# Per-token attention denominators: fp32 weights in a single buffer, summed by two 64×64 matmuls on the diagonal of the PE array

A Trainium2 kernel in raw Bass, reviewed for correctness before it was run.

## The reference

~~~python
import numpy as np
import jax
import jax.numpy as jnp
def _softmax(x, axis=-1):
    return jax.nn.softmax(x, axis=axis)
def _gelu(x):
    return jax.nn.gelu(x, approximate=True)
def _silu(x):
    return jax.nn.silu(x)
def _sigmoid(x):
    return jax.nn.sigmoid(x)
def _layernorm(x, axis=-1, eps=1e-05):
    m = jnp.mean(x, axis=axis, keepdims=True)
    v = jnp.var(x, axis=axis, keepdims=True)
    return (x - m) / jnp.sqrt(v + eps)
def _scatter_add(tgt, idx, src, axis=0):
    return tgt.at[idx].add(src)
def _segment_sum(src, seg, n):
    return jax.ops.segment_sum(src, seg, n)
kernel_name = 'mk_decoder_postln_d1_seqx_r4_cb35d7'
def setup_inputs(seed: int=0):
    np.random.seed(seed)
    _w = jnp.asarray
    def _rec_inputs():
        import jax
        import jax.numpy as jnp
        _rk = jax.random.key(seed)
        x = -9.806e-05 + 1 * jax.random.normal(jax.random.fold_in(_rk, 1), (4, 1024, 256), jnp.float32)
        _lenS = 1024 - jax.random.randint(jax.random.fold_in(_rk, 7), (4,), 0, max(1, 1024 // 4) + 1, jnp.int32)
        _lenS2 = 64 - jax.random.randint(jax.random.fold_in(_rk, 8), (4,), 0, max(1, 64 // 4) + 1, jnp.int32)
        _ctx_1024P = jax.random.normal(jax.random.fold_in(_rk, 11), (4, 16, 256), jnp.float32)
        _ctx_1024c = jax.random.dirichlet(jax.random.fold_in(_rk, 511), 0.3 * jnp.ones((16,), jnp.float32), (4, 64))
        _ctx_1024t = jnp.einsum('bsk,bkd->bsd', _ctx_1024c, _ctx_1024P)
        _ctx_1024t = _ctx_1024t * jax.lax.rsqrt(jnp.mean(jnp.square(_ctx_1024t)) + 1e-12) * 0.953939
        ctx_1024 = -1.52775e-05 + 0.999936 * (_ctx_1024t + 0.3 * jax.random.normal(jax.random.fold_in(_rk, 611), (4, 64, 256), jnp.float32))
        return (x, ctx_1024)
    x, ctx_1024 = _rec_inputs()
    def _L0_attn_setup():
        import jax, jax.numpy as jnp
        import numpy as np
        LN_EPS = 1e-05
        def _forward(x, W_in, conv_w, conv_b, a_param, W_out, ln_w, ln_b):
            B, T, D = x.shape
            K = conv_w.shape[-1]
            proj = jnp.einsum('btd,ed->bte', x, W_in)
            gate, val = (proj[..., :D], proj[..., D:])
            g = jax.nn.sigmoid(gate)
            v = jax.lax.conv_general_dilated(val.transpose(0, 2, 1), conv_w, window_strides=(1,), padding=[(K // 2, K // 2)], feature_group_count=D, dimension_numbers=('NCH', 'OIH', 'NCH'))
            v = (v + conv_b[None, :, None]).transpose(0, 2, 1)
            a = jnp.tanh(a_param)
            gv = g * v
            def step(h, u):
                h = a * h + u
                return (h, h)
            h0 = jnp.zeros((B, D), dtype=x.dtype)
            _, y = jax.lax.scan(step, h0, gv.transpose(1, 0, 2))
            y = y.transpose(1, 0, 2)
            res = x + jnp.einsum('btd,ed->bte', y, W_out)
            mu = jnp.mean(res, axis=-1, keepdims=True)
            var = jnp.mean(jnp.square(res - mu), axis=-1, keepdims=True)
            return (res - mu) * jax.lax.rsqrt(var + LN_EPS) * ln_w + ln_b
        key = jax.random.key(seed)
        ks = jax.random.split(key, 6)
        B, T, D, K = (8, 512, 256, 5)
        x = jax.random.normal(ks[0], (B, T, D), dtype=jnp.float32)
        W_in = jax.random.normal(ks[1], (2 * D, D), dtype=jnp.float32) * (1.0 / np.sqrt(D))
        conv_w = jax.random.normal(ks[2], (D, 1, K), dtype=jnp.float32) * (1.0 / np.sqrt(K))
        conv_b = jax.random.normal(ks[3], (D,), dtype=jnp.float32) * 0.1
        a_param = jax.random.normal(ks[4], (D,), dtype=jnp.float32)
        W_out = jax.random.normal(ks[5], (D, D), dtype=jnp.float32) * (1.0 / np.sqrt(D))
        ln_w = jnp.ones((D,), dtype=jnp.float32)
        ln_b = jnp.zeros((D,), dtype=jnp.float32)
        return {'x': x, 'W_in': W_in, 'conv_w': conv_w, 'conv_b': conv_b, 'a_param': a_param, 'W_out': W_out, 'ln_w': ln_w, 'ln_b': ln_b}
    _L0_attn_all = _L0_attn_setup()
    _L0_attn_in = {k: v for k, v in _L0_attn_all.items() if k in ('W_in', 'conv_w', 'conv_b', 'a_param', 'W_out', 'ln_w', 'ln_b')}
    del _L0_attn_all
    def _L0_xattn_setup():
        import jax, jax.numpy as jnp
        import numpy as np
        D = 256
        NUM_ITERS = 3
        EPS = 1e-06
        SCALE = D ** (-0.5)
        def rmsnorm(x, w, eps=EPS):
            return x * jax.lax.rsqrt(jnp.mean(x * x, axis=-1, keepdims=True) + eps) * w
        def gru_cell(x, h, wih, whh, bih, bhh):
            gx = x @ wih.T + bih
            gh = h @ whh.T + bhh
            xr, xz, xn = jnp.split(gx, 3, axis=-1)
            hr, hz, hn = jnp.split(gh, 3, axis=-1)
            r = jax.nn.sigmoid(xr + hr)
            z = jax.nn.sigmoid(xz + hz)
            n = jnp.tanh(xn + r * hn)
            return (1.0 - z) * n + z * h
        key = jax.random.key(seed)
        ks = jax.random.split(key, 8)
        B, K, M, d = (8, 64, 1024, D)
        w_std = d ** (-0.5)
        return {'slots': jax.random.normal(ks[0], (B, K, d), jnp.float32), 'P': jax.random.normal(ks[1], (B, M, d), jnp.float32), 'Wq': jax.random.normal(ks[2], (d, d), jnp.float32) * w_std, 'Wk': jax.random.normal(ks[3], (d, d), jnp.float32) * w_std, 'Wv': jax.random.normal(ks[4], (d, d), jnp.float32) * w_std, 'gru_wih': jax.random.normal(ks[5], (3 * d, d), jnp.float32) * w_std, 'gru_whh': jax.random.normal(ks[6], (3 * d, d), jnp.float32) * w_std, 'gru_bih': jnp.zeros((3 * d,), jnp.float32), 'gru_bhh': jnp.zeros((3 * d,), jnp.float32), 'slot_norm_w': jnp.ones((d,), jnp.float32), 'input_norm_w': jnp.ones((d,), jnp.float32)}
    _L0_xattn_all = _L0_xattn_setup()
    _L0_xattn_in = {k: v for k, v in _L0_xattn_all.items() if k in ('Wq', 'Wk', 'Wv', 'gru_wih', 'gru_whh', 'gru_bih', 'gru_bhh', 'slot_norm_w', 'input_norm_w')}
    del _L0_xattn_all
    def _L0_ffn_setup():
        import jax, jax.numpy as jnp
        import numpy as np
        B, S, H, E = (2, 2048, 256, 8)
        SCALE = 0.5
        key = jax.random.key(seed)
        k1, k2 = jax.random.split(key)
        x = jax.random.normal(k1, (B, S, H), dtype=jnp.float32)
        gate_w = jax.random.normal(k2, (E, H), dtype=jnp.float32) * 0.02
        coeff = SCALE * (1.0 + 0.05 * jnp.arange(E, dtype=jnp.float32))
        expert_w = coeff[:, None, None] * jnp.eye(H, dtype=jnp.float32)
        return {'x': x, 'gate_w': gate_w, 'expert_w': expert_w}
    _L0_ffn_all = _L0_ffn_setup()
    _L0_ffn_in = {k: v for k, v in _L0_ffn_all.items() if k in ('gate_w', 'expert_w')}
    del _L0_ffn_all
    return {'x': x, 'ctx_1024': ctx_1024, 'L0_attn_W_in': _L0_attn_in['W_in'], 'L0_attn_conv_w': _L0_attn_in['conv_w'], 'L0_attn_conv_b': _L0_attn_in['conv_b'], 'L0_attn_a_param': _L0_attn_in['a_param'], 'L0_attn_W_out': _L0_attn_in['W_out'], 'L0_attn_ln_w': _L0_attn_in['ln_w'], 'L0_attn_ln_b': _L0_attn_in['ln_b'], 'L0_xattn_Wq': _L0_xattn_in['Wq'], 'L0_xattn_Wk': _L0_xattn_in['Wk'], 'L0_xattn_Wv': _L0_xattn_in['Wv'], 'L0_xattn_gru_wih': _L0_xattn_in['gru_wih'], 'L0_xattn_gru_whh': _L0_xattn_in['gru_whh'], 'L0_xattn_gru_bih': _L0_xattn_in['gru_bih'], 'L0_xattn_gru_bhh': _L0_xattn_in['gru_bhh'], 'L0_xattn_slot_norm_w': _L0_xattn_in['slot_norm_w'], 'L0_xattn_input_norm_w': _L0_xattn_in['input_norm_w'], 'L0_ffn_gate_w': _L0_ffn_in['gate_w'], 'L0_ffn_expert_w': _L0_ffn_in['expert_w']}
def reference(x, ctx_1024, L0_attn_W_in, L0_attn_conv_w, L0_attn_conv_b, L0_attn_a_param, L0_attn_W_out, L0_attn_ln_w, L0_attn_ln_b, L0_xattn_Wq, L0_xattn_Wk, L0_xattn_Wv, L0_xattn_gru_wih, L0_xattn_gru_whh, L0_xattn_gru_bih, L0_xattn_gru_bhh, L0_xattn_slot_norm_w, L0_xattn_input_norm_w, L0_ffn_gate_w, L0_ffn_expert_w):
    import jax
    import jax.numpy as jnp
    def _L0_attn_ref(x, W_in, conv_w, conv_b, a_param, W_out, ln_w, ln_b):
        import jax, jax.numpy as jnp
        import numpy as np
        LN_EPS = 1e-05
        def _forward(x, W_in, conv_w, conv_b, a_param, W_out, ln_w, ln_b):
            B, T, D = x.shape
            K = conv_w.shape[-1]
            proj = jnp.einsum('btd,ed->bte', x, W_in)
            gate, val = (proj[..., :D], proj[..., D:])
            g = jax.nn.sigmoid(gate)
            v = jax.lax.conv_general_dilated(val.transpose(0, 2, 1), conv_w, window_strides=(1,), padding=[(K // 2, K // 2)], feature_group_count=D, dimension_numbers=('NCH', 'OIH', 'NCH'))
            v = (v + conv_b[None, :, None]).transpose(0, 2, 1)
            a = jnp.tanh(a_param)
            gv = g * v
            def step(h, u):
                h = a * h + u
                return (h, h)
            h0 = jnp.zeros((B, D), dtype=x.dtype)
            _, y = jax.lax.scan(step, h0, gv.transpose(1, 0, 2))
            y = y.transpose(1, 0, 2)
            res = x + jnp.einsum('btd,ed->bte', y, W_out)
            mu = jnp.mean(res, axis=-1, keepdims=True)
            var = jnp.mean(jnp.square(res - mu), axis=-1, keepdims=True)
            return (res - mu) * jax.lax.rsqrt(var + LN_EPS) * ln_w + ln_b
        return _forward(x, W_in, conv_w, conv_b, a_param, W_out, ln_w, ln_b)
    def _L0_xattn_ref(slots, P, Wq, Wk, Wv, gru_wih, gru_whh, gru_bih, gru_bhh, slot_norm_w, input_norm_w):
        import jax, jax.numpy as jnp
        import numpy as np
        D = 256
        NUM_ITERS = 3
        EPS = 1e-06
        SCALE = D ** (-0.5)
        def rmsnorm(x, w, eps=EPS):
            return x * jax.lax.rsqrt(jnp.mean(x * x, axis=-1, keepdims=True) + eps) * w
        def gru_cell(x, h, wih, whh, bih, bhh):
            gx = x @ wih.T + bih
            gh = h @ whh.T + bhh
            xr, xz, xn = jnp.split(gx, 3, axis=-1)
            hr, hz, hn = jnp.split(gh, 3, axis=-1)
            r = jax.nn.sigmoid(xr + hr)
            z = jax.nn.sigmoid(xz + hz)
            n = jnp.tanh(xn + r * hn)
            return (1.0 - z) * n + z * h
        Pn = rmsnorm(P, input_norm_w)
        k_proj = Pn @ Wk.T
        v_proj = Pn @ Wv.T
        for _ in range(NUM_ITERS):
            sn = rmsnorm(slots, slot_norm_w)
            q_proj = sn @ Wq.T
            scores = jnp.einsum('bkd,bmd->bkm', q_proj, k_proj) * SCALE
            attn = jax.nn.softmax(scores, axis=-2)
            attn = attn / (jnp.sum(attn, axis=-1, keepdims=True) + EPS)
            updates = jnp.einsum('bkm,bmd->bkd', attn, v_proj)
            slots = gru_cell(updates, slots, gru_wih, gru_whh, gru_bih, gru_bhh)
        return slots
    def _L0_ffn_ref(x, gate_w, expert_w):
        import jax, jax.numpy as jnp
        import numpy as np
        B, S, H, E = (2, 2048, 256, 8)
        SCALE = 0.5
        scores = jnp.einsum('bsh,eh->bse', x, gate_w)
        chosen = jnp.argmax(scores, axis=-1)
        onehot = jax.nn.one_hot(chosen, gate_w.shape[0], dtype=x.dtype)
        expert_out = jnp.einsum('bsh,efh->bsef', x, expert_w)
        return x + jnp.einsum('bsef,bse->bsf', expert_out, onehot)
    x = _layernorm(x + _L0_attn_ref(x, L0_attn_W_in, L0_attn_conv_w, L0_attn_conv_b, L0_attn_a_param, L0_attn_W_out, L0_attn_ln_w, L0_attn_ln_b), axis=-1)
    x = _layernorm(x + _L0_xattn_ref(x, ctx_1024, L0_xattn_Wq, L0_xattn_Wk, L0_xattn_Wv, L0_xattn_gru_wih, L0_xattn_gru_whh, L0_xattn_gru_bih, L0_xattn_gru_bhh, L0_xattn_slot_norm_w, L0_xattn_input_norm_w), axis=-1)
    x = _layernorm(x + _L0_ffn_ref(x, L0_ffn_gate_w, L0_ffn_expert_w), axis=-1)
    return x
_drawn_inputs = setup_inputs
def setup_inputs(seed=0):
    import zlib
    import numpy as np
    out = dict(_drawn_inputs(seed))
    spreads = {'L0_attn_ln_w': (1.0, 0.2),
     'L0_attn_ln_b': (0.0, 0.1),
     'L0_xattn_gru_bih': (0.0, 0.1),
     'L0_xattn_gru_bhh': (0.0, 0.1),
     'L0_xattn_slot_norm_w': (1.0, 0.6),
     'L0_xattn_input_norm_w': (1.0, 0.2)}
    factors = {'L0_ffn_gate_w': 8.0}
    for name, (base, spread) in spreads.items():
        noise = np.random.default_rng([zlib.crc32(name.encode()), seed]).standard_normal(out[name].shape)
        drawn = base * np.exp(spread * noise) if base else spread * noise
        out[name] = jnp.asarray(drawn.astype(out[name].dtype))
    for name, factor in factors.items():
        out[name] = (out[name] * factor).astype(out[name].dtype)
    return out
~~~

## The kernel before

This version passed the check below.

Parts that the change does not touch are left out, as marked.

~~~python
from contextlib import ExitStack
import concourse.bass as bass
from concourse import mybir
ALU = mybir.AluOpType
ACT = mybir.ActivationFunctionType
F32 = mybir.dt.float32
F32R = mybir.dt.float32r
I32 = mybir.dt.int32
AX_X = mybir.AxisListType.X
P = 128
BANK = 512
EPS_LN = 1e-5
EPS_RMS = 1e-6
EPS_ATTN = 1e-6
B = 4
ITERS = 3
RSQRT_SEED = 0x5F3759DF
PASSES = ((0, 0), (1, 0), (0, 1))
def decoder_layer(nc, x, xT, ctxT, vecs, w_inT, w_outT, wq, wkT, wvT, wihT, whhT, gateT, expertT,
                  lnw, lnb, ident_in, order_in, out, x1_dram):
    TOK, D = x.shape
    M = ctxT.shape[1] // B
    T = TOK // B
    C = D // P
    J = T // BANK
    TJ = BANK // P
    NT = T // P
    G3 = wihT.shape[1]
    E = gateT.shape[1]
    K = 5
    HALO = K // 2
    V_CB, V_A, V_SN, V_IN, V_BIH, V_BHH = K, K + 1, K + 2, K + 3, K + 4, K + 7
    NV = K + 10
    STEPS = ITERS * B
    U = J * C
    SCALE = float(D) ** -0.5
    ROW = D + 2
    REGION = P + TOK
    NS = E + 1
    CW = P + NS
    NTL = TOK // P + E - 1
    TG = 3
    NG = NTL // TG
    SKIP = 65536
# ... lines 45 to 50 left out
    rows = nc.dram_tensor("sorted_rows", (E * REGION + P, ROW), F32, kind="Internal").ap()
    ew_dram = nc.dram_tensor("expert_plus", (D, E * D), F32, kind="Internal").ap()
# ... lines 53 to 55 left out
    def chunks(w):
        return w.rearrange("(c p) n -> p c n", p=P)
    root = ExitStack()
    with root:
        def space(stack, side=None):
            def sb(name, shape, dt=F32):
                return stack.enter_context(nc.sbuf_tensor(name, shape, dt, side=side))
            return sb
        def sem(name):
            return root.enter_context(nc.semaphore(name))
        sb = space(root)
        psum = root.enter_context(nc.psum_tensor("psum", [P, 8, BANK], F32))
        alias = ExitStack()
        sba = space(alias)
        early_hi = sba("early_hi", [P, C * B * T])
        early_lo = sba("early_lo", [P, C * B * T + 2 * C * HALO])
        alias.close()
        slots = [sb("slots_hi", [P, C, B, T], F32R), sb("slots_lo", [P, C, B, T], F32R)]
        sb("slots_end", [P, 2 * C * HALO])
        full = sb("slots_full", [P, C, B, T])
        gru = sb("gru", [P, 2 * B, BANK])
        vec = sb("vec", [P, C, NV])
        ident = sb("ident", [P, P])
        mean_h = [sb(f"mean_half{h}", [P, P], F32R) for h in range(2)]
        ones_h = sb("ones_halves", [P, P], F32R)
        mean_f = sb("mean_f", [P, P])
        order = sb("order", [P, E])
        epsc = sb("epsc", [P, 3])
        small = sb("small", [P, 4])
        consts_in, consts_set = sem("consts_in"), sem("consts_set")
        s_hi, s_lo, sq_done, ssum_done = sem("s_hi"), sem("s_lo"), sem("sq_done"), sem("ssum_done")
        def col(c, i):
            return vec[:, c, i:i + 1]
        def rsqrt_steps(eng, link, v, y, t, eps):
            link(eng.tensor_scalar(v, v, eps, None, ALU.add))
            link(eng.tensor_scalar(t.bitcast(I32), v.bitcast(I32), 1, None, ALU.logical_shift_right))
            link(eng.tensor_scalar(y.bitcast(I32), t.bitcast(I32), -1, RSQRT_SEED, ALU.mult, ALU.add))
            for _ in range(3):
                link(eng.tensor_tensor(t, y, y, ALU.mult))
                link(eng.scalar_tensor_tensor(out=t, in0=t, scalar=-0.5, in1=v, op0=ALU.mult, op1=ALU.mult))
                link(eng.scalar_tensor_tensor(out=y, in0=t, scalar=1.5, in1=y, op0=ALU.add, op1=ALU.mult))
        RSQRT_OPS = 12
# ... lines 98 to 114 left out
        ln_act, off1, off2 = sem("ln_act"), sem("off1"), sem("off2")
        n1_done, n2_done = sem("n1_done"), sem("n2_done")
        ms_step, rr_act, diag_done, rr_mm = sem("ms_step"), sem("rr_act"), sem("diag_done"), sem("rr_mm")
        x1_T, x1_ev, x1_hi, x1_lo = sem("x1_T"), sem("x1_ev"), sem("x1_hi"), sem("x1_lo")
        x1_rest, x1_low = sem("x1_rest"), sem("x1_low")
        x1_saved = [sem(f"x1_saved_{i}") for i in range(2)]
        cx_in, kv_in, wq_in, w2_in, w4_in = sem("cx_in"), sem("kv_in"), sem("wq_in"), sem("w2_in"), sem("w4_in")
        ctx_sq, ctx_ms, ctx_act, ctx_n = sem("ctx_sq"), sem("ctx_ms"), sem("ctx_act"), sem("ctx_n")
        kv_scaled, neg_set = sem("kv_scaled"), sem("neg_set")
        k_mm, k_ev, v_mm, v_ev = sem("k_mm"), sem("k_ev"), sem("v_mm"), sem("v_ev")
        fold_mm, fold_ev = sem("fold_mm"), sem("fold_ev")
        vp_mm, vp_hi, vp_sub, vp_lo = sem("vp_mm"), sem("vp_hi"), sem("vp_sub"), sem("vp_lo")
        wh_hi, wh_lo = sem("wh_hi"), sem("wh_lo")
        bias_set = sem("bias_set")
        score_mm, topped, exped, inverted = sem("score_mm"), sem("topped"), sem("exped"), sem("inverted")
        stack_hi, stack_lo, d_mm, d_ln, d_rd = sem("stack_hi"), sem("stack_lo"), sem("d_mm"), sem("d_ln"), sem("d_rd")
        attn_done, at_hi, at_lo = sem("attn_done"), sem("at_hi"), sem("at_lo")
        r_mm, hn_mm, xn_mm, z_mm = sem("r_mm"), sem("hn_mm"), sem("xn_mm"), sem("z_mm")
        r_act, z_act, n_act, t_dve, t2_dve = sem("r_act"), sem("z_act"), sem("n_act"), sem("t_dve"), sem("t2_dve")
        d_pool, e_dve, s_dve = sem("d_pool"), sem("e_dve"), sem("s_dve")
        ss_mm, ss_ln, rstd_done = sem("ss_mm"), sem("ss_ln"), sem("rstd_done")
        rc_set, gw_in, g_mean, g_set = (
            sem("rc_set"), sem("gw_in"), sem("g_mean"), sem("g_set"))
        x1_in3 = [sem(f"x1_in3_{r}") for r in range(2)]
        w_add, w_mid, d_dve, ew_in = sem("w_add"), sem("w_mid"), sem("d_dve"), sem("ew_in")
        corner_set, plus_out = sem("corner_set"), sem("plus_out")
        tile_mm, score_ev, row_ev, sq_ev = sem("tile_mm"), sem("score_ev"), sem("row_ev"), sem("sq_ev")
        route, rank_mm, dest_step, send_set = (
            sem("route"), sem("rank_mm"), sem("dest_step"), sem("send_set"))
        row_out = [sem(f"row_out_{g}") for g in range(5)]
        tab, base_set, more_set = sem("tab"), sem("base_set"), sem("more_set")
        gat_in = [sem(f"gat_in_{r}") for r in range(4)]
        gat_first = [sem(f"gat_first_{i}") for i in range(3)]
        turn_mm, turn_ev, y_mm, bn_done, agg = (
            sem("turn_mm"), sem("turn_ev"), sem("y_mm"), sem("bn_done"), sem("agg"))
        var_done, ln_done, rs_done, nm_done, idx_done, out_ready = (
            sem("var_done"), sem("ln_done"), sem("rs_done"), sem("nm_done"), sem("idx_done"), sem("out_ready"))
        out_saved = [sem(f"out_saved_{r}") for r in range(4)]
        late = ExitStack()
        sbl = space(late)
        rowb = sbl("row_block", [P, 3 * NT, ROW])
        x1b = sbl("x1_block", [P, 2, C, BANK])
        junk = sbl("junk", [P, D])
        hot8 = [sbl(f"hot8_{i}", [P, E, NT + 1]) for i in range(2)]
        cum8 = [sbl(f"cum8_{i}", [P, E, NT + 1]) for i in range(2)]
        hot4 = [sbl(f"hot4_{i}", [P, E, TJ + 1]) for i in range(2)]
        cum4 = [sbl(f"cum4_{i}", [P, E, TJ + 1]) for i in range(2)]
        late.close()
        over = ExitStack()
        sbo = space(over)
        sbo("before_sums", [P, 2, T])
        stack_f = sbo("stack_f", [P, T])
        over.close()
        tmp = ExitStack()
        sb4 = space(tmp)
        inv = sb4("inv", [P, T])
        sc = sb4("sc", [P, T])
        stack = [sb4(f"stack{i}", [P, T], F32R) for i in range(2)]
        sb4("row_block_end", [P, 6 * NT])
        ssb = sb4("ss_block", [P, 2 * J, BANK])
        sqb = sb4("sq_block", [P, C, BANK])
        sb4("x1_place", [P, C, BANK])
        at = [sb4(f"at{i}", [P, T], F32R) for i in range(3)]
        eyeg = sb4("eye_and_gate", [P, C, CW])
        tri = sb4("tri", [P, P])
        ones_f = sb4("ones_f", [P, P])
        tok = sb4("tok", [P, B * NT], I32)
        i_col = sb4("i_col", [P, 1])
        i_tile = sb4("i_tile", [P, NTL])
        region = sb4("region", [P, E + 1])
        reset8 = sb4("reset8", [P, E, NT + 1])
        reset4 = sb4("reset4", [P, E, TJ + 1])
        scs = sb4("token_scores", [P, B * NT, NS])
        rt = sb4("route_tmp", [P, NT, E])
        mx = sb4("mx", [P, 2, NT])
        ssq = sb4("ssq", [P, B * NT])
        dest = sb4("dest", [P, B * NT], I32)
        R_B, Z_B, HN_B, XN_B, S_B = 0, 2, 4, 5, 6
        PAIRS = ITERS * 2
        QU = 2 * U
        NB = 2 * J
        LAST = PAIRS - 1
        UL = QU * LAST
        ew = full[:, :, 0:2, :].rearrange("p c b t -> p c (b t)")
        GROUPS = ((0, NT), (NT, NT), (2 * NT, NT), (3 * NT, TJ), (3 * NT + TJ, TJ))
        NGRP = len(GROUPS)
        BANK_OF = (6, 7, 6, 7, 6, 7, 6, 7, 6, 7, 6, 6, 7, 6, 7, 6, 7, 6, 7, 7, 6, 7, 6, 7, 7, 6, 7, 6, 7, 6, 4, 5)
        BEFORE = (None, None, 0, 1, 2, 3, 4, 5, 6, 7, 8, 10, None, 11, 12, 13, 14, 15, 16, 18, None, 19, 20, 21,
                  23, None, 24, 25, 26, 27, None, None)
        DEST_BEFORE = {12: 1, 20: 3, 25: 5}
        RANK_B = (7, 6, 6, 0, 0)
        RANK_AFTER = (9, 17, 22, None, 30)
        SOON = 3
        NSOON = 5 * TG
        NE = NSOON // TG
        NLAST = NTL - NSOON
# ... lines 211 to 244 left out
        def DF(u):
            return gru[:, 6 + u % 2, :]
        def blk(j):
            return slice(j * BANK, (j + 1) * BANK)
        def seq(k, h):
# ... lines 250 to 252 left out
        def block_of(i):
            return i // J, blk(i % J)
        def pair_banks(t):
            return t[:].rearrange("p (j n) -> p j n", j=J)
        tmp.close()
        p1 = ExitStack()
        sb1 = space(p1)
        wi = sb1("w_in", [P, C, 2 * D])
        xt = sb1("x_tm", [P, NT, D])
# ... lines 262 to 272 left out
        rrs = sb1("rrs", [P, B, NT])
        ring = ExitStack()
        sbg = space(ring, "right")
        og = sbg("out_tile", [P, 4 * TG, D])
        gat = sbg("gathered", [P, 4 * TG, ROW])
# ... lines 278 to 299 left out
        HG = G3 // 2
        BM = B * M
        CT = C * T
        H_AT, L_AT = 2 * CT, 2 * CT
# ... lines 304 to 322 left out
        GB, VB, OB = 0, 2, 4
        TBS = (6, 7, 0, 1)
        MB = 2
        TAPS = K - 1
        H2 = NT // 2
        WINDOWS = ((0, 1, 1, 0), (0, 2, 2, 1), (1, 2, 0, 2), (0, 1, 3, 0), (1, 2, 0, 3), (0, 1, 4, 0), (1, 2, 0, 4))
        FIRST = (0, 1, 3, 5)
        SECOND = (1, 2, 4, 6)
        def turn_bank(i):
            return TBS[i % 4] if i < H2 * (B - 1) else TBS[i % 2]
        def value_bank(i):
            return TBS[i % 2] if i < B else VB + i % 2
        def half(h):
            return slice(h * M, (h + 1) * M)
        def cols_of(j):
            return slice(j * BANK, (j + 1) * BANK)
        def tiles(j):
            return slice(j * TJ, (j + 1) * TJ)
        with nc.Block() as block:
            @block.sync
            def _(sp):
# ... lines 344 to 356 left out
                def save(b):
                    for j in range(J):
                        sp.wait_ge(x1_ev, H2 * b + H2 // J * (j + 1))
                        sp.dma_start(x1_f[:, :, b, cols_of(j)], full[:, :, b, cols_of(j)]).then_inc(x1_saved[b // 2], 16)
                sp.dma_start(wi[:, :, D:2 * D], chunks(w_inT)[:, :, D:2 * D]).then_inc(v1_in, 16)
                sp.dma_start(xF[0][:, :, cols_of(0)], xT_v[:, :, 0, cols_of(0)]).then_inc(x_in[0], 16)
                sp.dma_start(vec[:], vecs).then_inc(vec_in, 16)
                sp.dma_start(xF[0][:, :, cols_of(1)], xT_v[:, :, 0, cols_of(1)]).then_inc(xh_in, 16)
                sp.dma_start(wi[:, :, 0:D], chunks(w_inT)[:, :, 0:D]).then_inc(g1_in, 16)
                sp.dma_start(whh_r, chunks(whhT)).then_inc(w2_in, 16)
# ... lines 367 to 397 left out
                for c in range(C):
                    sp.dma_start(corner[:, c], corners(expertT, c), allow_slow_non_contiguous=True).then_inc(gw_in, 16)
                sp.dma_start(eyeg[:, :, P:P + E], chunks(gateT)).then_inc(gw_in, 16)
                sp.dma_start(ew_dram, expertT).then_inc(plus_out, 16)
                sp.wait_ge(plus_out, 16)
                sp.wait_ge(corner_set, 1)
                for c in range(C):
                    sp.dma_start(corners(ew_dram, c), corner[:, c], allow_slow_non_contiguous=True).then_inc(plus_out, 16)
                sp.wait_ge(ss_mm, NB * (PAIRS - 2))
                sp.wait_ge(ssum_done, NB * (PAIRS - 2))
# ... lines 408 to 443 left out
            def _(act):
# ... lines 445 to 546 left out
                def spread_roots(f, bank):
                    act.wait_ge(rr_mm, f + 1)
                    if f > 0:
                        act.wait_ge(attn_done, f)
                    act.activation(pair_banks(inv), psum[:, bank:bank + J, :], ACT.Copy,
                                   scale=float(D)).then_inc(rstd_done, 1)
                def first_exponentials():
                    act.wait_ge(topped, 2)
                    act.activation(sc[:], sc[:], ACT.Exp, bias=small[:, 1:2],
                                   accum_out=small[:, 2:3]).then_inc(exped, 1)
                def first_normaliser():
                    act.wait_ge(d_mm, 1)
                    act.activation(pair_banks(inv), psum[:, MB:MB + J, :], ACT.Ln, bias=epsc[:, 1:2]).then_inc(d_ln, 1)
                    act.wait_ge(d_ln, 1)
                    act.activation(inv[:], inv[:], ACT.Exp, scale=-1.0).then_inc(d_rd, 1)
                act.wait_ge(vec_in, 16)
                act.activation(acol[:], vec[:, :, V_A], ACT.Tanh).then_inc(consts_set, 1)
                act.wait_ge(consts_set, 14)
                values(0, 0)
                values(0, 1)
# ... lines 567 to 619 left out
                def rms(f):
                    act.wait_ge(ss_mm, NB * (f - 1))
                    act.wait_ge(attn_done, f)
                    act.preload_act_table_set("natural_log_exp_and_others")
                    act.activation(pair_banks(inv), psum[:, S_B:S_B + J, :], ACT.Ln,
                                   bias=epsc[:, 0:1]).then_inc(ss_ln, 1)
                    act.wait_ge(ss_ln, f - 1)
                    act.activation(inv[:], inv[:], ACT.Exp, scale=-0.5).then_inc(rstd_done, 1)
                    act.preload_act_table_set("sigmoid_and_others")
                def exponentials(f):
                    act.wait_ge(topped, 2 * f + 2)
                    act.activation(sc[:], sc[:], ACT.Exp, bias=small[:, 1:2],
                                   accum_out=small[:, 2:3]).then_inc(exped, 1)
                def normaliser(f):
                    act.wait_ge(d_mm, f + 1)
                    act.preload_act_table_set("natural_log_exp_and_others")
                    act.activation(pair_banks(inv), psum[:, S_B:S_B + J, :], ACT.Ln,
                                   bias=epsc[:, 1:2]).then_inc(d_ln, 1)
                    act.wait_ge(d_ln, f + 1)
                    act.activation(inv[:], inv[:], ACT.Exp, scale=-1.0).then_inc(d_rd, 1)
                    act.preload_act_table_set("sigmoid_and_others")
                def r_gate(k, q):
# ... lines 642 to 658 left out
                def squares(k, m):
                    h, j = m // J, m % J
                    act.wait_ge(s_dve, QU * k + C * (m + 1))
                    act.wait_ge(ssum_done, NB * k + m)
                    act.activation(sqb[:], full[:, :, seq(k, h), blk(j)], ACT.Square).then_inc(sq_done, 1)
                def row(n):
                    act.wait_ge(score_ev, n + 1)
# ... lines 666 to 735 left out
                for k in range(1, LAST):
# ... lines 737 to 770 left out
                    if not later:
                        act.wait_ge(d_mm, PAIRS)
                        act.wait_ge(at_lo, 2 * PAIRS)
                        row(0)
# ... lines 775 to 828 left out
            def _(pool):
# ... lines 830 to 840 left out
                for h in range(2):
                    mine, other = half(h), half(1 - h)
                    pool.memset(mean_h[h][:, mine].bitcast(F32), 1.0 / D).then_inc(consts_set, 1)
                    pool.memset(mean_h[h][:, other].bitcast(F32), 0.0).then_inc(consts_set, 1)
                pool.memset(mean_f[:], 1.0 / D)
                pool.memset(val[:, :, 0:HALO], 0.0).then_inc(consts_set, 1)
                pool.memset(val[:, :, HALO + T:], 0.0).then_inc(consts_set, 1)
                pool.memset(epsc[:, 0:1], EPS_RMS).then_inc(consts_set, 1)
                pool.memset(epsc[:, 1:2], EPS_ATTN).then_inc(consts_set, 1)
                pool.memset(epsc[:, 2:3], EPS_LN).then_inc(consts_set, 1)
                pool.memset(pad[:, 0:D], 0.0).then_inc(pad_set, 1)
                pool.memset(pad[:, D:D + 1], 1.0).then_inc(pad_set, 1)
# ... lines 853 to 859 left out
                def difference(k, q):
# ... lines 861 to 865 left out
                    if u > 1:
                        pool.wait_ge(e_dve, u - 1)
                    pool.tensor_tensor(DF(u), full[:, c, seq(k, h), blk(j)], X(u), ALU.subtract).then_inc(d_pool, 1)
                def add_squares(k, m):
                    n = NB * k + m
# ... lines 871 to 903 left out
                def f32_iota(t, pattern, base, mult):
                    pool.iota(t, pattern, base=base, channel_multiplier=mult,
                              allow_small_or_imprecise_dtypes=True).then_inc(rc_set, 1)
                def count_tables():
                    pool.wait_ge(out_mm, NT * B)
# ... lines 909 to 975 left out
            def _(pe):
                def project(b, lo=0, hi=C):
                    pe.wait_ge(x_in[b % 2], 16 * (b // 2 + 1))
                    for c in range(lo, hi):
                        n = C * b + c
                        for bank, done, free, at_col in ((VB, val_mm, val_ev, D + c * P), (GB, gate_mm, gate_ev, c * P)):
                            if n == 0 and bank == GB:
                                pe.wait_ge(g1_in, 16)
                            for j in range(J):
# ... lines 985 to 988 left out
                                for k in range(C):
                                    last = pe.matmul(psum[:, bank + j, :], wi[:, k, at_col:at_col + P],
                                                     xF[b % 2][:, k, cols_of(j)], start=k == 0, stop=k == C - 1)
                                last.then_inc(done, 1)
                def output(b):
# ... lines 994 to 1005 left out
                def transposes(b, lo=0, hi=NT):
# ... lines 1007 to 1010 left out
                    for t in range(lo, hi):
# ... lines 1012 to 1017 left out
                        for c in range(C):
                            at_col = c * D + (t % 2) * P
                            last = pe.matmul(psum[:, turn_bank(i), at_col:at_col + P],
                                             res[:, b % 2, t, c * P:(c + 1) * P], ident[:], is_transpose=True,
                                             start=t % 2 == 0 and c == 0, stop=b > 1, skip_group_check=True)
                        last.then_inc(x1_T, 1)
                def low_parts(b):
                    for q in range(H2):
                        i = H2 * b + q
                        pe.wait_ge(x1_hi, i + 1)
                        pe.matmul(psum[:, turn_bank(i), :].rearrange("p (c n) -> p c n", c=C), neg[:],
                                  slots[0][:, :, b, 2 * q * P:2 * (q + 1) * P], start=False, stop=True,
                                  skip_group_check=True).then_inc(x1_rest, 1)
                def context_square():
                    pe.wait_ge(ctx_sq, 1)
# ... lines 1033 to 1068 left out
                def value_rest(i):
                    b, h = i // 2, i % 2
                    pe.wait_ge(vp_hi, i + 1)
                    pe.matmul(psum[:, value_bank(i), 0:HG], neg[:], vp(0, b)[:, h * HG:(h + 1) * HG],
                              start=False, stop=True, skip_group_check=True).then_inc(vp_sub, 1)
                def spread(f, bank):
                    pe.wait_ge(diag_done, 2 * f + 2)
# ... lines 1076 to 1079 left out
                    for j in range(J):
                        for h in range(2):
                            last = pe.matmul(psum[:, bank + j, :], mean_h[h][:].bitcast(F32),
                                             diag[2 * f + h][:, cols_of(j)], start=h == 0, stop=h == 1)
                    last.then_inc(rr_mm, 1)
                def half_scores(f, bank):
                    for j in range(J):
                        for c in range(C):
                            for h in range(2):
                                b = seq(f, h)
                                last = pe.matmul(psum[half(h), bank + j, :], fold[:, c, b, :],
                                                 full[:, c, b, cols_of(j)], start=c == 0, stop=c == C - 1)
                        last.then_inc(score_mm, 1)
                def first_scores(f, bank):
                    pe.wait_ge(fold_ev, C)
                    pe.wait_ge(x1_ev, 2 * H2 * (f + 1))
                    pe.wait_ge(rstd_done, f + 1)
                    half_scores(f, bank)
                def first_sums():
                    pe.wait_ge(stack_lo, 1)
                    for j in range(J):
                        last = pe.matmul(psum[:, MB + j, :], ones_h[:].bitcast(F32), stack_f[:, cols_of(j)],
                                         start=True, stop=True)
                    last.then_inc(d_mm, 1)
                pe.wait_ge(v1_in, 16)
                project(0)
                project(1)
                context_square()
                pe.wait_ge(consts_in, 80)
                output(0)
                keys_and_values()
                folded()
                project(2)
                value_input(0)
                value_input(1)
                value_rest(0)
                value_rest(1)
                output(1)
# ... lines 1118 to 1136 left out
                output(3)
                spread(0, MB)
                first_scores(0, MB)
                transposes(2)
                first_sums()
                def mean_squares(f):
                    pe.wait_ge(ssum_done, NB * (f - 1))
                    pe.wait_ge(d_ln, f)
                    for j in range(J):
                        for h in range(2):
                            pe.matmul(psum[half(h), S_B + j, :], mean_f[:, 0:M], ssb[:, J * h + j, :],
                                      start=True, stop=True).then_inc(ss_mm, 1)
                def scores(f):
                    pe.wait_ge(s_dve, QU * (f - 1))
                    pe.wait_ge(ss_ln, f - 1)
                    half_scores(f, S_B)
                def sums(f):
                    pe.wait_ge(stack_lo, f + 1)
                    for j in range(J):
                        for d in range(2):
                            last = pe.matmul(psum[:, S_B + j, :], ones_h[:], stack[d][:, blk(j)],
                                             start=d == 0, stop=d == 1)
                    last.then_inc(d_mm, 1)
                def gate_mean():
                    pe.wait_ge(gw_in, 16 * (C + 1))
                    pe.wait_ge(d_ln, PAIRS)
                    for c in range(C):
                        last = pe.matmul(psum[:, S_B, 0:E], mean_f[:], eyeg[:, c, P:P + E], start=c == 0, stop=c == C - 1)
                    last.then_inc(g_mean, 1)
                def token_tile(n):
                    b, i = n // NT, n // TJ
                    if n == 0:
                        pe.wait_ge(g_set, 1)
                        pe.wait_ge(rc_set, 11 + 2 * C)
                    if i < 4:
                        pe.wait_ge(w_add, i + 1)
                    elif i < 2 * B - 1:
# ... lines 1174 to 1188 left out
                    for c in range(C):
                        last = pe.matmul(psum[:, BANK_OF[n], c * CW:(c + 1) * CW], full[:, c, b, tok_cols],
                                         eyeg[:, c, :], start=True, stop=True)
                    last.then_inc(tile_mm, 1)
                def ranks(g):
# ... lines 1194 to 1202 left out
                    if g in (SOON - 1, NGRP - 1):
                        pe.matmul(counts(g), ones_f[:], cum(g)[:, :, n], start=True, stop=True)
                    pe.matmul(rank_rows(g), tri[:], hot(g)[:, :, 1:1 + n], start=True, stop=False)
                    pe.matmul(rank_rows(g), ones_f[:], cum(g)[:, :, 0:n], start=False, stop=True).then_inc(rank_mm, 1)
                def unit(k, q, between=None):
                    h, j, c = place(q)
                    b, u = seq(k, h), QU * k + q
                    between = between or {}
                    def hidden(gate):
                        return [(wh[w][:, i, gate * D + c * P:gate * D + (c + 1) * P], slots[d][:, i, b, blk(j)])
                                for i in range(C) for w, d in PASSES]
                    def update(gate):
                        return [(vp(w, b)[:, gate * D + c * P:gate * D + (c + 1) * P],
                                 at[(2 * k + h) % 3][:, blk(j)]) for w in range(2)]
                    def run(bank, pairs, start=True, stop=True):
                        for i, (w, d) in enumerate(pairs):
                            last = pe.matmul(psum[:, bank, :], w, d, start=start and i == 0,
# ... lines 1220 to 1372 left out
            def _(dve):
# ... lines 1374 to 1434 left out
                def lows(b, lo=0, hi=H2):
                    for q in range(lo, hi):
# ... lines 1437 to 1439 left out
                        dve.tensor_tensor(slots[1][:, :, b, tok_cols], full[:, :, b, tok_cols],
                                          slots[0][:, :, b, tok_cols].bitcast(F32), ALU.subtract).then_inc(x1_lo, 1)
                def second(b, lo=0, hi=J):
                    for j in range(lo, hi):
# ... lines 1444 to 1457 left out
                def hidden_parts():
                    dve.wait_ge(w2_in, 16)
                    dve.tensor_copy(wh[0][:], whh_r).then_inc(wh_hi, 1)
                    dve.wait_ge(wh_hi, 1)
                    dve.tensor_tensor(wh[1][:], whh_r, wh[0][:].bitcast(F32), ALU.subtract).then_inc(wh_lo, 1)
                def add_biases():
                    for c in range(C):
                        dve.tensor_tensor(brz[:, c, :], vec[:, c, V_BIH:V_BIH + 2], vec[:, c, V_BHH:V_BHH + 2],
                                          ALU.add).then_inc(bias_set, 1)
                def first_tops():
                    dve.wait_ge(rstd_done, 1)
                    dve.wait_ge(score_mm, J)
                    dve.tensor_tensor_reduce(pair_banks(sc), psum[:, MB:MB + J, :], pair_banks(inv), scale=1.0,
                                             scalar=-3.0e38, op0=ALU.mult, op1=ALU.max,
                                             accum_out=small[:, 0:1]).then_inc(topped, 1)
                    dve.wait_ge(topped, 1)
                    dve.tensor_scalar(small[:, 1:2], small[:, 0:1], -1.0, None, ALU.mult).then_inc(topped, 1)
                def first_weights():
                    dve.wait_ge(exped, 1)
                    dve.reciprocal(small[:, 3:4], small[:, 2:3]).then_inc(inverted, 1)
                    dve.wait_ge(inverted, 1)
                    dve.tensor_scalar(stack_f[:], sc[:], small[:, 3:4], None, ALU.mult).then_inc(stack_lo, 1)
                def first_attention(h):
                    if h == 0:
                        dve.wait_ge(d_rd, 1)
                        dve.wait_ge(stack_lo, 1)
                        dve.tensor_tensor(sc[:], stack_f[:], inv[:], ALU.mult).then_inc(attn_done, 1)
                        dve.wait_ge(attn_done, 1)
                    mine, other = half(h), half(1 - h)
                    dve.tensor_copy(at[h][mine, :], sc[mine, :]).then_inc(at_hi, 1)
                    dve.wait_ge(at_hi, h + 1)
                    dve.tensor_tensor(at[h][other, :], sc[mine, :], at[h][mine, :].bitcast(F32),
                                      ALU.subtract).then_inc(at_lo, 1)
                for h in range(2):
                    mine, other = half(h), half(1 - h)
                    dve.memset(ones_h[mine, mine].bitcast(F32), 1.0).then_inc(consts_set, 1)
                    dve.memset(ones_h[mine, other].bitcast(F32), 0.0).then_inc(consts_set, 1)
                dve.wait_ge(vec_in, 16)
                add_biases()
                dve.wait_ge(consts_set, 14)
                hidden_parts()
                taps(0, 0)
                taps(0, 1)
                scan(0, 0)
                scan(0, 1)
                taps(1, 0)
                dve.wait_ge(consts_in, 80)
                residual(0)
                tap_step(1, 1, 0)
                offsets(0)
                for i in range(1, TAPS):
                    tap_step(1, 1, i)
# ... lines 1510 to 1541 left out
                offsets(6)
                first_attention(1)
                def tops(f):
                    dve.wait_ge(rstd_done, f + 1)
                    dve.wait_ge(at_lo, 2 * f)
                    dve.wait_ge(score_mm, J * f + J)
                    dve.tensor_tensor_reduce(pair_banks(sc), psum[:, S_B:S_B + J, :], pair_banks(inv), scale=1.0,
                                             scalar=-3.0e38, op0=ALU.mult, op1=ALU.max,
                                             accum_out=small[:, 0:1]).then_inc(topped, 1)
                    dve.wait_ge(topped, 2 * f + 1)
                    dve.tensor_scalar(small[:, 1:2], small[:, 0:1], -1.0, None, ALU.mult).then_inc(topped, 1)
                def weights(f):
                    dve.wait_ge(exped, f + 1)
                    dve.reciprocal(small[:, 3:4], small[:, 2:3]).then_inc(inverted, 1)
                    dve.wait_ge(inverted, f + 1)
                    dve.tensor_scalar(stack[0][:], sc[:], small[:, 3:4], None, ALU.mult).then_inc(stack_hi, 1)
                    dve.wait_ge(stack_hi, f)
                    dve.scalar_tensor_tensor(out=stack[1][:], in0=sc[:], scalar=small[:, 3:4],
                                             in1=stack[0][:].bitcast(F32), op0=ALU.mult,
                                             op1=ALU.subtract).then_inc(stack_lo, 1)
                def attention(f):
                    dve.wait_ge(d_rd, f + 1)
                    dve.scalar_tensor_tensor(out=sc[:], in0=sc[:], scalar=small[:, 3:4], in1=inv[:],
                                             op0=ALU.mult, op1=ALU.mult).then_inc(attn_done, 1)
                    dve.wait_ge(attn_done, f + 1)
                def spread_attention(f, h):
                    n = 2 * f + h
                    a = at[n % 3]
                    mine, other = half(h), half(1 - h)
                    if n > 2:
                        dve.wait_ge(z_mm, U * (n - 2))
                    dve.tensor_copy(a[mine, :], sc[mine, :]).then_inc(at_hi, 1)
                    dve.wait_ge(at_hi, n + 1)
                    dve.tensor_tensor(a[other, :], sc[mine, :], a[mine, :].bitcast(F32),
                                      ALU.subtract).then_inc(at_lo, 1)
                def hidden_part(k, q):
                    c, u = q % C, QU * k + q
# ... lines 1579 to 1590 left out
                def mix(k, q, between=None):
                    h, j, c = place(q)
                    u = QU * k + q
                    if k == LAST and q > 2:
                        dve.wait_ge(n_act, u + 1)
                        dve.tensor_tensor(DF(u), full[:, c, seq(k, h), blk(j)], X(u), ALU.subtract).then_inc(d_dve, 1)
                        dve.wait_ge(d_dve, q - 2)
                    else:
# ... lines 1599 to 1605 left out
                    dve.wait_ge(e_dve, u + 1)
                    dve.tensor_tensor(full[:, c, seq(k, h), blk(j)], X(u), Z(u), ALU.add).then_inc(s_dve, 1)
                def high(k, m):
                    h, j = m // J, m % J
                    dve.wait_ge(s_dve, QU * k + C * (m + 1))
                    dve.tensor_copy(slots[0][:, :, seq(k, h), blk(j)],
                                    full[:, :, seq(k, h), blk(j)]).then_inc(s_hi, 1)
                def settle(k, q):
                    mix(k, q)
                    if q % C == C - 1 and k + 2 < PAIRS:
                        high(k, q // C)
                def gate_centre():
                    dve.wait_ge(g_mean, 1)
                    gm = psum[:, S_B, 0:E].rearrange("p (a n) -> p a n", a=1).broadcast_to([P, C, E])
                    dve.tensor_tensor(eyeg[:, :, P:P + E], eyeg[:, :, P:P + E], gm, ALU.subtract).then_inc(g_set, 1)
                def score(n):
                    dve.wait_ge(tile_mm, n + 1)
# ... lines 1623 to 1956 left out
_NAMES = ['x', 'xT', 'ctxT', 'vecs', 'w_inT', 'w_outT', 'wq', 'wkT', 'wvT', 'wihT', 'whhT', 'gateT', 'expertT',
          'lnw', 'lnb', 'ident', 'order']
def kernel(x, ctx_1024, L0_attn_W_in, L0_attn_conv_w, L0_attn_conv_b, L0_attn_a_param, L0_attn_W_out, L0_attn_ln_w,
# ... lines 1960 to 1976 left out
    arrays = {
# ... lines 1978 to 1985 left out
        'order': np.tile(np.arange(n_exp, 0, -1, dtype=np.float32), (128, 1)),
# ... lines 1987 to 1989 left out
    for name in _NAMES:
        a = np.ascontiguousarray(arrays[name])
        maps[f"in_{name}"] = a
        args.append(nc.dram_tensor(f"in_{name}", a.shape, mybir.dt.from_np(a.dtype), kind="ExternalInput").ap())
    out = nc.dram_tensor("out_0", rows.shape, mybir.dt.float32, kind="ExternalOutput").ap()
    x1 = nc.dram_tensor("x1_scratch", rows.shape, mybir.dt.float32, kind="Internal").ap()
# ... lines 1996 to 1999 left out
~~~

## The change

The attention weights are normalised over the tokens. The change then sums them over the 64 context positions of each of the two batches held in the partition halves. It replaces the rounded high and low float32r parts and the 128×128 block-diagonal ones matrix with one fp32 buffer `stack`. Each half is summed by its own 64×64 matmul of ones, reading and writing only that half's partitions. This saves a Vector pass per pair after the first, merges the separate first-pair buffer into the same one, and keeps the denominators in full fp32.

~~~diff
--- before.py
+++ after.py
@@ -76,9 +76,9 @@
         gru = sb("gru", [P, 2 * B, BANK])
         vec = sb("vec", [P, C, NV])
         ident = sb("ident", [P, P])
         mean_h = [sb(f"mean_half{h}", [P, P], F32R) for h in range(2)]
-        ones_h = sb("ones_halves", [P, P], F32R)
+        ones_h = sb("ones_halves", [P, P])
         mean_f = sb("mean_f", [P, P])
         order = sb("order", [P, E])
         epsc = sb("epsc", [P, 3])
         small = sb("small", [P, 4])
@@ -126,9 +126,9 @@
         vp_mm, vp_hi, vp_sub, vp_lo = sem("vp_mm"), sem("vp_hi"), sem("vp_sub"), sem("vp_lo")
         wh_hi, wh_lo = sem("wh_hi"), sem("wh_lo")
         bias_set = sem("bias_set")
         score_mm, topped, exped, inverted = sem("score_mm"), sem("topped"), sem("exped"), sem("inverted")
-        stack_hi, stack_lo, d_mm, d_ln, d_rd = sem("stack_hi"), sem("stack_lo"), sem("d_mm"), sem("d_ln"), sem("d_rd")
+        stack_set, d_mm, d_ln, d_rd = sem("stack_set"), sem("d_mm"), sem("d_ln"), sem("d_rd")
         attn_done, at_hi, at_lo = sem("attn_done"), sem("at_hi"), sem("at_lo")
         r_mm, hn_mm, xn_mm, z_mm = sem("r_mm"), sem("hn_mm"), sem("xn_mm"), sem("z_mm")
         r_act, z_act, n_act, t_dve, t2_dve = sem("r_act"), sem("z_act"), sem("n_act"), sem("t_dve"), sem("t2_dve")
         d_pool, e_dve, s_dve = sem("d_pool"), sem("e_dve"), sem("s_dve")
@@ -159,18 +159,14 @@
         cum8 = [sbl(f"cum8_{i}", [P, E, NT + 1]) for i in range(2)]
         hot4 = [sbl(f"hot4_{i}", [P, E, TJ + 1]) for i in range(2)]
         cum4 = [sbl(f"cum4_{i}", [P, E, TJ + 1]) for i in range(2)]
         late.close()
-        over = ExitStack()
-        sbo = space(over)
-        sbo("before_sums", [P, 2, T])
-        stack_f = sbo("stack_f", [P, T])
-        over.close()
         tmp = ExitStack()
         sb4 = space(tmp)
         inv = sb4("inv", [P, T])
         sc = sb4("sc", [P, T])
-        stack = [sb4(f"stack{i}", [P, T], F32R) for i in range(2)]
+        stack = sb4("stack", [P, T])
+        sb4("stack_place", [P, T])
         sb4("row_block_end", [P, 6 * NT])
         ssb = sb4("ss_block", [P, 2 * J, BANK])
         sqb = sb4("sq_block", [P, C, BANK])
         sb4("x1_place", [P, C, BANK])
@@ -1095,12 +1091,14 @@
                     pe.wait_ge(x1_ev, 2 * H2 * (f + 1))
                     pe.wait_ge(rstd_done, f + 1)
                     half_scores(f, bank)
                 def first_sums():
-                    pe.wait_ge(stack_lo, 1)
+                    pe.wait_ge(stack_set, 1)
                     for j in range(J):
-                        last = pe.matmul(psum[:, MB + j, :], ones_h[:].bitcast(F32), stack_f[:, cols_of(j)],
-                                         start=True, stop=True)
+                        for h in range(2):
+                            mine = half(h)
+                            last = pe.matmul(psum[mine, MB + j, :], ones_h[mine, mine], stack[mine, cols_of(j)],
+                                             start=True, stop=True)
                     last.then_inc(d_mm, 1)
                 pe.wait_ge(v1_in, 16)
                 project(0)
                 project(1)
@@ -1150,13 +1148,14 @@
                     pe.wait_ge(s_dve, QU * (f - 1))
                     pe.wait_ge(ss_ln, f - 1)
                     half_scores(f, S_B)
                 def sums(f):
-                    pe.wait_ge(stack_lo, f + 1)
+                    pe.wait_ge(stack_set, f + 1)
                     for j in range(J):
-                        for d in range(2):
-                            last = pe.matmul(psum[:, S_B + j, :], ones_h[:], stack[d][:, blk(j)],
-                                             start=d == 0, stop=d == 1)
+                        for h in range(2):
+                            mine = half(h)
+                            last = pe.matmul(psum[mine, S_B + j, :], ones_h[mine, mine], stack[mine, blk(j)],
+                                             start=True, stop=True)
                     last.then_inc(d_mm, 1)
                 def gate_mean():
                     pe.wait_ge(gw_in, 16 * (C + 1))
                     pe.wait_ge(d_ln, PAIRS)
@@ -1475,24 +1474,24 @@
                 def first_weights():
                     dve.wait_ge(exped, 1)
                     dve.reciprocal(small[:, 3:4], small[:, 2:3]).then_inc(inverted, 1)
                     dve.wait_ge(inverted, 1)
-                    dve.tensor_scalar(stack_f[:], sc[:], small[:, 3:4], None, ALU.mult).then_inc(stack_lo, 1)
+                    dve.tensor_scalar(stack[:], sc[:], small[:, 3:4], None, ALU.mult).then_inc(stack_set, 1)
                 def first_attention(h):
                     if h == 0:
                         dve.wait_ge(d_rd, 1)
-                        dve.wait_ge(stack_lo, 1)
-                        dve.tensor_tensor(sc[:], stack_f[:], inv[:], ALU.mult).then_inc(attn_done, 1)
+                        dve.wait_ge(stack_set, 1)
+                        dve.tensor_tensor(sc[:], stack[:], inv[:], ALU.mult).then_inc(attn_done, 1)
                         dve.wait_ge(attn_done, 1)
                     mine, other = half(h), half(1 - h)
                     dve.tensor_copy(at[h][mine, :], sc[mine, :]).then_inc(at_hi, 1)
                     dve.wait_ge(at_hi, h + 1)
                     dve.tensor_tensor(at[h][other, :], sc[mine, :], at[h][mine, :].bitcast(F32),
                                       ALU.subtract).then_inc(at_lo, 1)
                 for h in range(2):
                     mine, other = half(h), half(1 - h)
-                    dve.memset(ones_h[mine, mine].bitcast(F32), 1.0).then_inc(consts_set, 1)
-                    dve.memset(ones_h[mine, other].bitcast(F32), 0.0).then_inc(consts_set, 1)
+                    dve.memset(ones_h[mine, mine], 1.0).then_inc(consts_set, 1)
+                    dve.memset(ones_h[mine, other], 0.0).then_inc(consts_set, 1)
                 dve.wait_ge(vec_in, 16)
                 add_biases()
                 dve.wait_ge(consts_set, 14)
                 hidden_parts()
@@ -1553,13 +1552,9 @@
                 def weights(f):
                     dve.wait_ge(exped, f + 1)
                     dve.reciprocal(small[:, 3:4], small[:, 2:3]).then_inc(inverted, 1)
                     dve.wait_ge(inverted, f + 1)
-                    dve.tensor_scalar(stack[0][:], sc[:], small[:, 3:4], None, ALU.mult).then_inc(stack_hi, 1)
-                    dve.wait_ge(stack_hi, f)
-                    dve.scalar_tensor_tensor(out=stack[1][:], in0=sc[:], scalar=small[:, 3:4],
-                                             in1=stack[0][:].bitcast(F32), op0=ALU.mult,
-                                             op1=ALU.subtract).then_inc(stack_lo, 1)
+                    dve.tensor_scalar(stack[:], sc[:], small[:, 3:4], None, ALU.mult).then_inc(stack_set, 1)
                 def attention(f):
                     dve.wait_ge(d_rd, f + 1)
                     dve.scalar_tensor_tensor(out=sc[:], in0=sc[:], scalar=small[:, 3:4], in1=inv[:],
                                              op0=ALU.mult, op1=ALU.mult).then_inc(attn_done, 1)
~~~

## The check

The check is the build for the chip, then a run in the instruction-level simulator with its race detector on. The run must end, and the outputs must be finite and agree with the reference within bounds. The ways it can end:

A. it passes
B. a data race: two accesses to the same memory (SBUF, PSUM or DRAM) that nothing orders, a PSUM bank conflict among them
C. a semaphore race: a wait that different increments can meet, or an increment or clear that is not ordered with a wait and can change what the wait sees
D. deadlock or hang: instructions wait on each other for ever, whether the build finds the cycle, the simulator stops, or the run times out
E. NaN or inf turns up in an output or on the way
F. wrong values: finite, but they differ from the reference by more than the check allows
G. a read of memory that was never written or still holds another tile's data, or an access out of bounds
H. the build refuses the kernel: no space, an operand or instruction that the hardware rules do not allow, or a check of the builder such as low-precision accumulation
I. the chip stops the program with an error

## The review, before the run

**Memory layout.** Previously `stack_f` sat after `before_sums` `[P, 2, T]`, at the address of `stack[0]`. Now `stack` follows `inv` and `sc` (T each), so it has that same address. `stack_place` keeps the T words of `stack[1]`. The part under `row_block` is still 4·1024 + 48 + 2048 = 6192 = 24·258 words, so nothing after it moves. Early overlap with the `p1` tensors is as it was for `stack_f`, written at the same point in the program.

**`stack_set` counts.** `first_weights` adds 1, and `weights(f)` adds 1 for f = 1..5, giving 6 = PAIRS. `first_sums` waits for 1 and `sums(f)` for f + 1. These are the old `stack_lo` counts. Only DVE increments the semaphore, in queue order, so no other increment can satisfy a wait.

**Reuse of `stack`.** PE reads it in `sums(f-1)`, and DVE rewrites it in `weights(f)`. The chain is `d_mm` to `d_ln` to `d_rd`, then `dve.wait_ge(d_rd, …)` in `attention(f-1)`, which precedes `tops(f)` and `weights(f)` on DVE. `first_attention` also reads `stack`, and it is followed by `dve.wait_ge(attn_done, 1)` before any rewrite.

**The removed wait on `stack_hi`.** It ordered the low-part op after the high-part op. That low-part op is gone. `wait_ge(inverted, f + 1)` still covers `small[:, 3:4]` and everything before the reciprocal. The in-place write of `sc` in `attention(f)` waits for `d_rd`, which can only follow `stack_set` f + 1, so the tensor_scalar has finished reading `sc`.

**Matmul shapes.** `ones_h[mine, mine]` is K = 64, M = 64. `stack[mine, …]` is 64×512, and the output is `psum[mine, bank, :]`, one bank. Both inputs start at partition 0 or 64, and the output starts at the same one, so the tiles are (0,0) and (64,64). Both operands are now F32. Column tiles at 64 already run in `mean_squares` and `half_scores`. A row tile at 64 is the new element in the visible code, and the Trainium skill (Advanced Engine Details and Errata) lists 64×64 tiling.

**PSUM, the place that deserves the least trust.** Two different row tiles write one bank back to back and may overlap. The Trainium skill (PSUM — Partial Sum Buffer) quotes the vendor as forbidding different row tiles in one bank at once, but its measured error is for one bank × quadrant. Here h = 0 writes quadrants 0–1 and h = 1 writes quadrants 2–3, so the two never meet. `start=True` likewise clears the written-bits only in the written quadrants, so neither half clears the other's bits. All 128 partitions of both banks are written before ACT reads them.

**One increment per pair.** `last.then_inc(d_mm, 1)` sits on the final (64,64) matmul. The Trainium skill (TensorE: Matmul & The Clock Gate) says that matmuls complete in program order even across tiles, so this covers all four. `half_scores` already relies on the same property across column tiles.

**PSUM against other engines.** `sums(f)` writes S_B after `stack_set`, hence after `tops(f)` read the scores. ACT reads after `d_mm`. `mean_squares` and `gate_mean` wait for `d_ln`. None of this changed.

**Constants.** The four `ones_h` memsets remain, so `consts_set` still reaches 14. The zero blocks are no longer read by the visible sums. PE reaches `first_sums` only through `stack_set`, long after DVE passed `consts_set` 14.

**Numerics.** The off-diagonal terms were products with zero, so dropping them changes nothing. One fp32 pass is at least as exact as the two rounded parts. A flipped expert choice would only rescale a row by 1 + coeff, which the last layer norm nearly cancels.

**Build.** Every visible use of `stack_f`, `stack[d]`, `stack_hi` and `stack_lo` is replaced. A leftover name in an omitted line would stop the build, but the change would then have had to miss it. `stack` as a parameter of `space` is local and does not clash.

A 0.86, B 0.04, C 0.01, D 0.01, E 0.01, F 0.02, G 0.01, H 0.03, I 0.01

Forecast: A

## The result

The version passed the check. It also gave the right result on a Trainium2 chip.

## Why

The version passed, and its result on the chip was right. The riskiest places hold for the reasons below.

**Two row tiles in one PSUM bank.** For each `j`, the `h` loop writes `psum[mine, S_B + j, :]`, once on partitions 0–63 and once on 64–127. The operands `ones_h[mine, mine]` and `stack[mine, blk(j)]` start at the same partition as the output, so the tiles are (0,0) and (64,64). The PSUM page cited in the review reports measured collisions between row tiles on one bank and the same 32-partition quadrant. These two outputs share no quadrant.

**`start=True` on both halves.** The same page says that such a matmul clears the written-bits only in the quadrants it writes. The second half therefore does not clear the first half's bits. It also needs its own clear, because `half_scores(f, S_B)` had already set bits there. A small slip would be to copy `start=h == 0, stop=h == 1` from `spread`. By that rule, partitions 64–127 would then, on the chip, add the sums onto old scores (not run).

**One increment for four matmuls.** `last.then_inc(d_mm, 1)` stands after both loops, so `d_mm` rises once per pair, and ACT waits for `d_mm` at f + 1. Matmuls complete in program order, so the last one covers the rest. With the increment inside the `h` loop there would be four per pair, and ACT's `Ln` could start before the banks were complete (not run).

**One buffer for every pair.** PE reads `stack` in `sums(f-1)`, and DVE rewrites it in `weights(f)`. Between them lies `d_mm`, then `d_ln`, then `d_rd`, and DVE takes `dve.wait_ge(d_rd, f + 1)` in `attention` before the next pair's weights. For the first pair, `first_attention` also reads `stack`, and `dve.wait_ge(attn_done, 1)` closes that read.

**The removed DVE wait.** `dve.wait_ge(stack_hi, f)` ordered the low part behind the high part it read. Only one op is left, and `dve.wait_ge(inverted, f + 1)` still orders it after the reciprocal. The in-place write of `sc` waits for `d_rd`. That cannot arrive before `stack_set`, so the read of `sc` has finished.

**Counts.** `stack_set` gets one increment from `first_weights` and one from each `weights(f)`, f = 1 to 5. The waits are 1 and f + 1, as they were with `stack_lo`.

**Addresses.** `inv` and `sc` take 2·1024 words, so `stack` starts where `stack_f` did. `stack_place` keeps the second 1024. The sum up to `sqb` is 4096 + 48 + 2048 = 6192 = 24·258 words, the size of `row_block`. Without `stack_place`, `sqb` would start 1024 words earlier, inside `row_block`, and the second half of `x1_block` would fall on `at[0]` (not run).

**Values.** The dropped blocks of `ones_h` hold 0.0, so their products added nothing. The fp32 buffer replaces a float32r high part plus its remainder, so it gives up no accuracy that the old form had.

The evidence does not settle whether the two halves overlap in time in the array, how large the remaining error is, or how much time the change saves.

## On a chip

A simulator pass alone would leave open whether two row tiles writing one bank in different quadrants are free of a collision on silicon. The PSUM page quotes the vendor's rule against row tiles accessing one bank at the same time, and measures the error only for one bank and quadrant. Here the run on the chip gave the right result.

## The review in hindsight

The review forecast A and was right. The deciding step was the PSUM paragraph: "h = 0 writes quadrants 0–1 and h = 1 writes quadrants 2–3, so the two never meet." It set the quoted vendor rule against the measured condition, and settled the written-bits by the same partition split.

The reuse of `stack` was closed by following `d_mm`, `d_ln` and `d_rd` back to a wait on DVE itself. The address sum of 6192 words on both sides showed why `stack_place` has to stay.

One argument was weaker than the rest. On leftover names, "the change would then have had to miss it" is a presumption and not a line of code; the successful build is what closed it. The numerics step was argued by comparison with the old form and gave no error bound, which was enough for a replacement that is no less exact.

## What to carry to other kernels

When a block-diagonal matmul is split into tiles on the diagonal, check that the outputs lie in different 32-partition quadrants and that each tile carries its own `start`, since the clear reaches only the quadrants written. Keep one increment, attached to the last tile's matmul itself, and match it to the reader's count. When two buffers become one, follow each reader's completion back to a wait on the engine that rewrites it. When a tensor leaves an overlaid layout, add up the words again for everything behind it.
